# A change to a kernel

A Trainium2 kernel in Tile. Each change is traced through the code before it is run; then its result is given, and at the end why.

## The inputs

The reference program's inputs, by name, type and shape:

~~~text
L0_attn_x: float32 [4, 1024, 256]
L0_attn_norm_scale: float32 [256]
L0_attn_w_in: float32 [256, 1024]
L0_attn_conv_w: float32 [4, 1, 512]
L0_attn_conv_b: float32 [512]
L0_attn_A_log: float32 [512, 16]
L0_attn_D: float32 [512]
L0_attn_w_xproj: float32 [512, 48]
L0_attn_w_dt: float32 [16, 512]
L0_attn_b_dt: float32 [512]
L0_attn_w_out: float32 [512, 256]
L0_ffn_norm_weight: float32 [256]
L0_ffn_router_w: float32 [8, 256]
L0_ffn_sw1: float32 [256, 1024]
L0_ffn_sb1: float32 [1024]
L0_ffn_sw2: float32 [1024, 256]
L0_ffn_sb2: float32 [256]
L0_ffn_ew1: float32 [8, 256, 1024]
L0_ffn_eb1: float32 [8, 1024]
L0_ffn_ew2: float32 [8, 1024, 256]
L0_ffn_eb2: float32 [8, 256]
~~~

## The kernel

This version passes the check below.

~~~python
from contextlib import ExitStack
import concourse.bass as bass
import concourse.tile as tile
from concourse import mybir
from concourse.masks import make_identity
from concourse._compat import with_exitstack
F32 = mybir.dt.float32
AF = mybir.ActivationFunctionType
ALU = mybir.AluOpType
AX = mybir.AxisListType
P = 128
NSEQ, SEQ, D = 4, 1024, 256
DI = 2 * D
N = 16
R = 16
K = 4
H = 1024
E = 8
TOPK = 2
TC = 512
NCH = SEQ // TC
TT = TC // P
KD = D // P
KB = DI // P
HB = H // P
NPROJ = R + 2 * N
CW, CB, CD, CDT, CA = 0, K, K + 1, K + 2, K + 3
NCHAN = K + 3 + N
SHARED = E
@with_exitstack
def mamba_moe_kernel(
    ctx: ExitStack,
    tc: tile.TileContext,
    x: bass.AP,
    norms: bass.AP,
    w_in: bass.AP,
    chan: bass.AP,
    w_xproj: bass.AP,
    w_dt: bass.AP,
    w_out: bass.AP,
    router: bass.AP,
    b1: bass.AP,
    b2: bass.AP,
    sw1: bass.AP,
    sw2: bass.AP,
    ew1: bass.AP,
    ew2: bass.AP,
    out: bass.AP,
):
    nc = tc.nc
    const = ctx.enter_context(tc.tile_pool(name="const", bufs=1))
    small = ctx.enter_context(tc.tile_pool(name="small", bufs=3))
    one = ctx.enter_context(tc.tile_pool(name="one", bufs=1))
    two = ctx.enter_context(tc.tile_pool(name="two", bufs=2))
    hid = ctx.enter_context(tc.tile_pool(name="hid", bufs=HB + HB // 2))
    ps_mix = ctx.enter_context(tc.tile_pool(name="ps_mix", bufs=4, space=bass.MemoryType.PSUM))
    ps_up = ctx.enter_context(tc.tile_pool(name="ps_up", bufs=2, space=bass.MemoryType.PSUM))
    ps_dn = ctx.enter_context(tc.tile_pool(name="ps_dn", bufs=2, space=bass.MemoryType.PSUM))
    def load_x(b, c):
        t = two.tile([P, TT, D], F32, tag="x", name=f"x_{b}_{c}")
        nc.sync.dma_start(t, x[b, c * TC : (c + 1) * TC, :].rearrange("(t p) d -> p t d", p=P))
        return t
    first_x = load_x(0, 0)
    norms_sb = const.tile([P, 2, KD], F32, tag="norms", name="norms_sb")
    nc.sync.dma_start(norms_sb, norms)
    w_in_sb = const.tile([P, KD, 2 * DI], F32, tag="w_in", name="w_in_sb")
    nc.sync.dma_start(w_in_sb, w_in.rearrange("(k p) m -> p k m", p=P))
    chan_sb = const.tile([P, KB, NCHAN], F32, tag="chan", name="chan_sb")
    nc.sync.dma_start(chan_sb, chan.rearrange("(k p) m -> p k m", p=P))
    w_xp_sb = const.tile([P, KB, NPROJ], F32, tag="w_xp", name="w_xp_sb")
    nc.sync.dma_start(w_xp_sb, w_xproj.rearrange("(k p) m -> p k m", p=P))
    w_dt_sb = const.tile([R, DI], F32, tag="w_dt", name="w_dt_sb")
    nc.sync.dma_start(w_dt_sb, w_dt)
    w_out_sb = const.tile([P, KB, D], F32, tag="w_out", name="w_out_sb")
    nc.sync.dma_start(w_out_sb, w_out.rearrange("(k p) m -> p k m", p=P))
    router_sb = const.tile([P, KD, E], F32, tag="router", name="router_sb")
    nc.sync.dma_start(router_sb, router.rearrange("(k p) e -> p k e", p=P))
    b1_sb = const.tile([P, E + 1, HB], F32, tag="b1", name="b1_sb")
    nc.sync.dma_start(b1_sb, b1)
    b2_sb = const.tile([E + 1, D], F32, tag="b2", name="b2_sb")
    nc.sync.dma_start(b2_sb, b2)
    ident = const.tile([P, P], F32, tag="ident", name="ident")
    make_identity(nc, ident)
    before = const.tile([P, E, E], F32, tag="before", name="before")
    nc.gpsimd.memset(before, 1.0)
    nc.gpsimd.affine_select(
        out=before,
        in_=before,
        pattern=[[1, E], [-1, E]],
        compare_op=ALU.is_gt,
        fill=0.0,
        base=0,
        channel_multiplier=0,
    )
    a_sb = chan_sb[:, :, CA : CA + N]
    nc.scalar.activation(a_sb, a_sb, AF.Exp)
    nc.vector.tensor_scalar(a_sb, a_sb, -1.0, None, ALU.mult)
    state = const.tile([P, KB, N], F32, tag="state", name="state")
    halo = const.tile([P, KB, K - 1], F32, tag="halo", name="halo")
    def rsqrt(v, eps, name):
        ve = small.tile([P, TT], F32, tag="ve", name=f"ve_{name}")
        nc.vector.tensor_scalar(ve, v, eps, None, ALU.add)
        ln = small.tile([P, TT], F32, tag="ln", name=f"ln_{name}")
        nc.scalar.activation(ln, ve, AF.Ln)
        y = small.tile([P, TT], F32, tag="y0", name=f"y0_{name}")
        nc.scalar.activation(y, ln, AF.Exp, scale=-0.5)
        t = small.tile([P, TT], F32, tag="nt", name=f"nt_{name}")
        nc.vector.tensor_tensor(t, y, y, ALU.mult)
        nc.vector.tensor_tensor(t, t, ve, ALU.mult)
        nc.vector.tensor_scalar(t, t, -0.5, 1.5, ALU.mult, ALU.add)
        r = small.tile([P, TT], F32, tag="rstd", name=f"rstd_{name}")
        nc.vector.tensor_tensor(r, y, t, ALU.mult)
        return r
    def stats(src, name):
        mv = small.tile([P, TT, 2], F32, tag="mv", name=f"mv_{name}")
        for t in range(TT):
            st = small.tile([P, 6], F32, tag="bnst", name=f"bnst_{name}_{t}")
            nc.vector.bn_stats(st, src[:, t, :])
            nc.vector.bn_aggr(mv[:, t, :], st)
        return mv
    def rms_rstd(src, eps, name):
        mv = stats(src, name)
        ms = small.tile([P, TT], F32, tag="ms", name=f"ms_{name}")
        nc.vector.tensor_tensor(ms, mv[:, :, 0], mv[:, :, 0], ALU.mult)
        nc.vector.tensor_tensor(ms, ms, mv[:, :, 1], ALU.add)
        return rsqrt(ms, eps, name)
    def normed_T(src, rstd, which, dst, name):
        hn = one.tile([P, TT, D], F32, tag="hn", name=f"hn_{name}")
        for t in range(TT):
            nc.vector.tensor_scalar(hn[:, t, :], src[:, t, :], rstd[:, t : t + 1], None, ALU.mult)
        for k in range(KD):
            pt = ps_mix.tile([P, TC], F32, tag="mix", name=f"pt_{name}_{k}")
            for t in range(TT):
                nc.tensor.transpose(
                    pt[:, t * P : (t + 1) * P], hn[:, t, k * P : (k + 1) * P], ident
                )
            nc.scalar.activation(
                dst[:, k, :], pt, AF.Identity, scale=norms_sb[:, which, k : k + 1]
            )
    def layernorm(src, dst, name):
        mv = stats(src, name)
        rstd = rsqrt(mv[:, :, 1], 1e-5, name)
        for t in range(TT):
            nc.vector.tensor_scalar(
                dst[:, t, :], src[:, t, :], mv[:, t, 0:1], rstd[:, t : t + 1],
                ALU.subtract, ALU.mult,
            )
    def mixer(b, xs_in, made):
        acc = two.tile([P, NCH * TT, D], F32, tag="acc", name=f"acc_{b}")
        x1T = two.tile([P, KD, SEQ], F32, tag="x1T", name=f"x1T_{b}")
        comb = two.tile([P, NCH * TT, E + 1], F32, tag="comb", name=f"comb_{b}")
        combT = one.tile([E + 1, SEQ], F32, tag="combT", name=f"combT_{b}")
        made[b] = (acc, x1T, comb, combT)
        nc.gpsimd.memset(comb[:, :, E : E + 1], 1.0)
        for c in range(NCH):
            s = f"{b}_{c}"
            x_sb = xs_in.pop((b, c))
            nxt = (b, c + 1) if c + 1 < NCH else (b + 1, 0)
            if nxt[0] < NSEQ:
                xs_in[nxt] = load_x(*nxt)
            rstd = rms_rstd(x_sb, 1e-5, f"r1_{s}")
            hT = one.tile([P, KD, TC], F32, tag="hT", name=f"hT_{s}")
            normed_T(x_sb, rstd, 0, hT, f"n1_{s}")
            yield
            xpad = one.tile([P, KB, K - 1 + TC], F32, tag="xpad", name=f"xpad_{s}")
            res = one.tile([P, KB, TC], F32, tag="res", name=f"res_{s}")
            if c == 0:
                nc.gpsimd.memset(xpad[:, :, 0 : K - 1], 0.0)
            else:
                nc.gpsimd.tensor_copy(xpad[:, :, 0 : K - 1], halo)
            for m in range(2 * KB):
                pi = ps_mix.tile([P, TC], F32, tag="mix", name=f"pi_{s}_{m}")
                for k in range(KD):
                    nc.tensor.matmul(
                        pi, lhsT=w_in_sb[:, k, m * P : (m + 1) * P], rhs=hT[:, k, :],
                        start=(k == 0), stop=(k == KD - 1),
                    )
                if m < KB:
                    nc.scalar.copy(xpad[:, m, K - 1 :], pi)
                else:
                    sg = two.tile([P, TC], F32, tag="sg", name=f"sg_{s}_{m}")
                    nc.scalar.activation(sg, pi, AF.Sigmoid)
                    nc.vector.tensor_tensor(res[:, m - KB, :], pi, sg, ALU.mult)
                yield
            if c + 1 < NCH:
                nc.gpsimd.tensor_copy(halo, xpad[:, :, TC:])
            xs = one.tile([P, KB, TC], F32, tag="xs", name=f"xs_{s}")
            for k in range(KB):
                xk = xs[:, k, :]
                nc.vector.tensor_scalar(
                    xk, xpad[:, k, 0:TC], chan_sb[:, k, CW : CW + 1], chan_sb[:, k, CB : CB + 1],
                    ALU.mult, ALU.add,
                )
                for j in range(1, K):
                    nc.vector.scalar_tensor_tensor(
                        xk, xpad[:, k, j : j + TC], chan_sb[:, k, CW + j : CW + j + 1], xk,
                        ALU.mult, ALU.add,
                    )
                sg = two.tile([P, TC], F32, tag="sg", name=f"sgc_{s}_{k}")
                nc.scalar.activation(sg, xk, AF.Sigmoid)
                nc.vector.tensor_tensor(xk, xk, sg, ALU.mult)
                yield
            pp = ps_mix.tile([NPROJ, TC], F32, tag="mix", name=f"pp_{s}")
            for k in range(KB):
                nc.tensor.matmul(
                    pp, lhsT=w_xp_sb[:, k, :], rhs=xs[:, k, :], start=(k == 0), stop=(k == KB - 1)
                )
            proj = one.tile([NPROJ, TC], F32, tag="proj", name=f"proj_{s}")
            nc.scalar.copy(proj, pp)
            delta = one.tile([P, KB, TC], F32, tag="delta", name=f"delta_{s}")
            y = one.tile([P, KB, TC], F32, tag="y", name=f"y_{s}")
            for k in range(KB):
                pz = ps_mix.tile([P, TC], F32, tag="mix", name=f"pz_{s}_{k}")
                nc.tensor.matmul(
                    pz, lhsT=w_dt_sb[:, k * P : (k + 1) * P], rhs=proj[0:R, :], start=True, stop=True
                )
                bdt = chan_sb[:, k, CDT : CDT + 1]
                dk = delta[:, k, :]
                za = two.tile([P, TC], F32, tag="sp_e", name=f"za_{s}_{k}")
                nc.scalar.activation(za, pz, AF.Abs, bias=bdt)
                nc.vector.tensor_scalar(dk, pz, bdt, 0.0, ALU.add, ALU.max)
                nc.scalar.activation(za, za, AF.Exp, scale=-1.0)
                u = two.tile([P, TC], F32, tag="sp_u", name=f"u_{s}_{k}")
                nc.vector.tensor_scalar(u, za, 1.0, None, ALU.add)
                lu = two.tile([P, TC], F32, tag="sg", name=f"lu_{s}_{k}")
                nc.scalar.activation(lu, u, AF.Ln)
                nc.vector.scalar_tensor_tensor(u, u, 1.0, za, ALU.subtract, ALU.subtract)
                nc.gpsimd.tensor_tensor(lu, lu, u, ALU.subtract)
                nc.gpsimd.tensor_tensor(dk, dk, lu, ALU.add)
                nc.vector.tensor_scalar(
                    y[:, k, :], xs[:, k, :], chan_sb[:, k, CD : CD + 1], None, ALU.mult
                )
                nc.gpsimd.tensor_tensor(xs[:, k, :], xs[:, k, :], dk, ALU.mult)
                yield
            for n in range(N):
                bc = []
                for row in (R + n, R + N + n):
                    pb = ps_mix.tile([P, TC], F32, tag="mix", name=f"pb_{s}_{row}")
                    nc.tensor.matmul(
                        pb, lhsT=ident[0:NPROJ, row : row + 1].to_broadcast([NPROJ, P]), rhs=proj,
                        start=True, stop=True,
                    )
                    bc.append(pb)
                for k in range(KB):
                    da = two.tile([P, TC], F32, tag="da", name=f"da_{s}_{n}_{k}")
                    nc.scalar.activation(
                        da, delta[:, k, :], AF.Exp, scale=chan_sb[:, k, CA + n : CA + n + 1]
                    )
                    db = two.tile([P, TC], F32, tag="db", name=f"db_{s}_{n}_{k}")
                    nc.vector.tensor_tensor(db, xs[:, k, :], bc[0], ALU.mult)
                    hs = two.tile([P, TC], F32, tag="hs", name=f"hs_{s}_{n}_{k}")
                    st = state[:, k, n : n + 1]
                    nc.vector.tensor_tensor_scan(
                        hs, da, db, 0.0 if c == 0 else st, ALU.mult, ALU.add
                    )
                    if c + 1 < NCH:
                        nc.gpsimd.tensor_copy(st, hs[:, TC - 1 : TC])
                    hc = two.tile([P, TC], F32, tag="hc", name=f"hc_{s}_{n}_{k}")
                    nc.vector.tensor_tensor(hc, hs, bc[1], ALU.mult)
                    nc.gpsimd.tensor_tensor(y[:, k, :], y[:, k, :], hc, ALU.add)
                    yield
            for k in range(KB):
                nc.gpsimd.tensor_tensor(y[:, k, :], y[:, k, :], res[:, k, :], ALU.mult)
            summed = one.tile([P, TT, D], F32, tag="summed", name=f"summed_{s}")
            for t in range(TT):
                po = ps_mix.tile([P, D], F32, tag="mix", name=f"po_{s}_{t}")
                for k in range(KB):
                    nc.tensor.matmul(
                        po, lhsT=y[:, k, t * P : (t + 1) * P], rhs=w_out_sb[:, k, :],
                        start=(k == 0), stop=(k == KB - 1),
                    )
                nc.vector.scalar_tensor_tensor(
                    summed[:, t, :], x_sb[:, t, :], 2.0, po, ALU.mult, ALU.add
                )
                yield
            tiles = slice(c * TT, (c + 1) * TT)
            x1 = acc[:, tiles, :]
            layernorm(summed, x1, f"l1_{s}")
            yield
            rstd = rms_rstd(x1, 1e-8, f"r2_{s}")
            normed_T(x1, rstd, 1, x1T[:, :, c * TC : (c + 1) * TC], f"n2_{s}")
            yield
            pr = ps_mix.tile([P, TT, E], F32, tag="mix", name=f"pr_{s}")
            for t in range(TT):
                for k in range(KD):
                    nc.tensor.matmul(
                        pr[:, t, :],
                        lhsT=x1T[:, k, c * TC + t * P : c * TC + (t + 1) * P],
                        rhs=router_sb[:, k, :],
                        start=(k == 0), stop=(k == KD - 1),
                    )
            probs = small.tile([P, TT, E], F32, tag="probs", name=f"probs_{s}")
            nc.scalar.activation(probs, pr, AF.Sigmoid)
            full = [P, TT, E, E]
            other = probs.unsqueeze(2).to_broadcast(full)
            own = probs.unsqueeze(3).to_broadcast(full)
            ahead = one.tile(full, F32, tag="ahead", name=f"ahead_{s}")
            tie = one.tile(full, F32, tag="tie", name=f"tie_{s}")
            nc.vector.tensor_tensor(ahead, other, own, ALU.is_gt)
            nc.vector.tensor_tensor(tie, other, own, ALU.is_equal)
            nc.vector.tensor_tensor(tie, tie, before.unsqueeze(1).to_broadcast(full), ALU.mult)
            nc.vector.tensor_tensor(ahead, ahead, tie, ALU.add)
            rank = small.tile([P, TT, E], F32, tag="rank", name=f"rank_{s}")
            nc.vector.tensor_reduce(rank, ahead, AX.X, ALU.add)
            nc.vector.scalar_tensor_tensor(
                rank, rank, float(TOPK), probs, ALU.is_lt, ALU.mult
            )
            den = small.tile([P, TT], F32, tag="den", name=f"den_{s}")
            nc.vector.tensor_reduce(den, rank, AX.X, ALU.add)
            nc.vector.tensor_scalar(den, den, 1e-6, None, ALU.add)
            rden = small.tile([P, TT], F32, tag="rden", name=f"rden_{s}")
            nc.vector.reciprocal(rden, den)
            nc.vector.tensor_tensor(
                comb[:, tiles, 0:E], rank, rden.unsqueeze(2).to_broadcast([P, TT, E]), ALU.mult
            )
            pc = ps_mix.tile([E + 1, TC], F32, tag="mix", name=f"pc_{s}")
            for t in range(TT):
                nc.tensor.transpose(
                    pc[:, t * P : (t + 1) * P], comb[:, c * TT + t, :], ident
                )
            nc.scalar.copy(combT[:, c * TC : (c + 1) * TC], pc)
            yield
    def load_expert(b, e):
        w1 = two.tile([P, KD, H], F32, tag="w1", name=f"w1_{b}_{e}")
        w2 = two.tile([P, HB, D], F32, tag="w2", name=f"w2_{b}_{e}")
        nc.sync.dma_start(w1, (sw1 if e == SHARED else ew1[e]).rearrange("(k p) h -> p k h", p=P))
        nc.sync.dma_start(w2, (sw2 if e == SHARED else ew2[e]).rearrange("(k p) o -> p k o", p=P))
        return w1, w2
    order = [SHARED, *range(E)]
    def experts(b, made):
        acc, x1T, comb, combT = made.pop(b)
        units = [(e, c) for e in order for c in range(NCH)]
        weights = {}
        def up(e, c, some, hidden):
            w1 = weights[e][0]
            for m in some:
                pu = ps_up.tile([P, TC], F32, tag="up", name=f"pu_{b}_{e}_{c}_{m}")
                for k in range(KD):
                    nc.tensor.matmul(
                        pu, lhsT=w1[:, k, m * P : (m + 1) * P], rhs=x1T[:, k, c * TC : (c + 1) * TC],
                        start=(k == 0), stop=(k == KD - 1),
                    )
                h = hid.tile([P, TC], F32, tag="h", name=f"h_{b}_{e}_{c}_{m}")
                nc.scalar.activation(h, pu, AF.Relu, bias=b1_sb[:, e, m : m + 1])
                hidden.append(h)
                yield
        def down(e, c, hidden):
            w2 = weights[e][1]
            for t in range(TT):
                tok = c * TT + t
                pd = ps_dn.tile([P, D], F32, tag="dn", name=f"pd_{b}_{e}_{tok}")
                for m in range(HB):
                    nc.tensor.matmul(
                        pd, lhsT=hidden[m][:, t * P : (t + 1) * P], rhs=w2[:, m, :],
                        start=(m == 0), stop=(m == HB - 1 and e != SHARED),
                    )
                if e == SHARED:
                    nc.tensor.matmul(
                        pd, lhsT=combT[:, tok * P : (tok + 1) * P], rhs=b2_sb, start=False, stop=True
                    )
                    nc.vector.tensor_tensor(acc[:, tok, :], acc[:, tok, :], pd, ALU.add)
                else:
                    nc.vector.scalar_tensor_tensor(
                        acc[:, tok, :], pd, comb[:, tok, e : e + 1], acc[:, tok, :],
                        ALU.mult, ALU.add,
                    )
                yield
        half = HB // 2
        weights[order[0]] = load_expert(b, order[0])
        hidden = []
        yield from up(*units[0], range(half), hidden)
        for i, (e, c) in enumerate(units):
            if c == 0 and e != order[-1]:
                nxt = order[order.index(e) + 1]
                weights[nxt] = load_expert(b, nxt)
            yield from up(e, c, range(half, HB), hidden)
            ahead = []
            if i + 1 < len(units):
                yield from up(*units[i + 1], range(half), ahead)
            yield from down(e, c, hidden)
            hidden = ahead
        for c in range(NCH):
            o = acc[:, c * TT : (c + 1) * TT, :]
            layernorm(o, o, f"l2_{b}_{c}")
            nc.sync.dma_start(
                out[b, c * TC : (c + 1) * TC, :].rearrange("(t p) d -> p t d", p=P), o
            )
            yield
    xs_in, made = {(0, 0): first_x}, {}
    n_mixer = sum(1 for _ in mixer(0, xs_in, made))
    n_experts = len(order) * NCH * (HB + TT) + NCH
    for b in range(NSEQ):
        side = mixer(b + 1, xs_in, made) if b + 1 < NSEQ else iter(())
        due = 0.0
        for _ in experts(b, made):
            due += n_mixer / (n_experts - 2 * NCH)
            while due >= 1.0:
                due -= 1.0
                next(side, None)
        for _ in side:
            pass
def kernel(**inputs):
    import numpy as np
    import concourse.bacc as bacc
    from concourse.bass_utils import run_bass_kernel_spmd as run
    a = {k: np.asarray(v) for k, v in inputs.items()}
    m = {k[len("L0_attn_") :]: v for k, v in a.items() if k.startswith("L0_attn_")}
    f = {k[len("L0_ffn_") :]: v for k, v in a.items() if k.startswith("L0_ffn_")}
    def column(v):
        return v.reshape(-1, 1)
    arrays = {
        "x": m["x"],
        "norms": np.stack([m["norm_scale"], f["norm_weight"]]).reshape(2, KD, P).transpose(2, 0, 1),
        "w_in": m["w_in"],
        "chan": np.concatenate(
            [
                m["conv_w"].reshape(K, DI).T,
                column(m["conv_b"]),
                column(m["D"]),
                column(m["b_dt"]),
                m["A_log"],
            ],
            axis=1,
        ),
        "w_xproj": m["w_xproj"],
        "w_dt": m["w_dt"],
        "w_out": m["w_out"],
        "router": f["router_w"].T,
        "b1": np.concatenate([f["eb1"], f["sb1"].reshape(1, H)]).reshape(E + 1, HB, P).transpose(2, 0, 1),
        "b2": np.concatenate([f["eb2"], f["sb2"].reshape(1, D)]),
        "sw1": f["sw1"],
        "sw2": f["sw2"],
        "ew1": f["ew1"],
        "ew2": f["ew2"],
    }
    arrays = {f"in_{k}": np.ascontiguousarray(v) for k, v in arrays.items()}
    nc = bacc.Bacc("TRN2", target_bir_lowering=False, num_devices=1)
    args = [
        nc.dram_tensor(k, v.shape, mybir.dt.from_np(v.dtype), kind="ExternalInput").ap()
        for k, v in arrays.items()
    ]
    out = nc.dram_tensor("out", (NSEQ, SEQ, D), F32, kind="ExternalOutput").ap()
    with tile.TileContext(nc) as tc:
        mamba_moe_kernel(tc, *args, out)
    r = run(nc, [arrays], core_ids=[0])
    return r.results[0]["out"]
~~~

## The check

Each version is built for the chip and then run in the instruction-level simulator with its race detector on. The run must end, and the outputs must be finite and agree with the reference within bounds. A version can fail by a data race, a semaphore race, a deadlock, NaN or inf, wrong values, a read of memory that it has not written, or a refusal by the build. The simulator fills memory that was never written with NaN and refuses most reads of bytes that still belong to an earlier tile. Tile gives a tile its slot at its first write; tiles of one tag take their slots in the order in which the code first writes them, while other ready work may be reordered; a deadlock over slots is found when the kernel is built. The race detector takes semaphore waits and drains, with what follows from them, as order. Queue order serves between TensorE's matmuls and transposes, except in the row-tile case below; on another engine it does not order a compute instruction's write after an earlier compute instruction's read, whatever the distance. It also counts as data races, when nothing orders them, two engines on one PSUM bank and 32-partition quadrant, reads included; two matmuls from different row tiles of one tiling mode into one bank and quadrant; and two Pool instructions in which different Q7 cores both read or both write the same 16 partitions, the cores being counted from each operand's start partition. A wait on an engine's compute instruction covers its earlier compute instructions. Most reads of SBUF or PSUM bytes last written under another tensor's name are refused, padding included.

## Change 1, to the kernel above

~~~diff
--- before.py
+++ after.py
@@ -27,6 +27,12 @@
 CW, CB, CD, CDT, CA = 0, K, K + 1, K + 2, K + 3
 NCHAN = K + 3 + N
 SHARED = E
+BS = 256
+BT = BS // P
+NB = SEQ * TOPK // BS + E - 1
+NS = NB * BS
+ST = NCH * TT
+I32, U32 = mybir.dt.int32, mybir.dt.uint32
 @with_exitstack
 def mamba_moe_kernel(
     ctx: ExitStack,
@@ -49,10 +55,11 @@
 ):
     nc = tc.nc
     const = ctx.enter_context(tc.tile_pool(name="const", bufs=1))
-    small = ctx.enter_context(tc.tile_pool(name="small", bufs=3))
+    small = ctx.enter_context(tc.tile_pool(name="small", bufs=2))
     one = ctx.enter_context(tc.tile_pool(name="one", bufs=1))
     two = ctx.enter_context(tc.tile_pool(name="two", bufs=2))
     hid = ctx.enter_context(tc.tile_pool(name="hid", bufs=HB + HB // 2))
+    dram = ctx.enter_context(tc.tile_pool(name="dram", bufs=2, space=bass.MemoryType.DRAM))
     ps_mix = ctx.enter_context(tc.tile_pool(name="ps_mix", bufs=4, space=bass.MemoryType.PSUM))
     ps_up = ctx.enter_context(tc.tile_pool(name="ps_up", bufs=2, space=bass.MemoryType.PSUM))
     ps_dn = ctx.enter_context(tc.tile_pool(name="ps_dn", bufs=2, space=bass.MemoryType.PSUM))
@@ -75,8 +82,6 @@
     nc.sync.dma_start(w_out_sb, w_out.rearrange("(k p) m -> p k m", p=P))
     router_sb = const.tile([P, KD, E], F32, tag="router", name="router_sb")
     nc.sync.dma_start(router_sb, router.rearrange("(k p) e -> p k e", p=P))
-    b1_sb = const.tile([P, E + 1, HB], F32, tag="b1", name="b1_sb")
-    nc.sync.dma_start(b1_sb, b1)
     b2_sb = const.tile([E + 1, D], F32, tag="b2", name="b2_sb")
     nc.sync.dma_start(b2_sb, b2)
     ident = const.tile([P, P], F32, tag="ident", name="ident")
@@ -92,6 +97,20 @@
         base=0,
         channel_multiplier=0,
     )
+    upper = const.tile([P, P], F32, tag="upper", name="upper")
+    ones = const.tile([P, P], F32, tag="ones", name="ones")
+    nc.gpsimd.memset(ones, 1.0)
+    nc.gpsimd.memset(upper, 1.0)
+    nc.gpsimd.affine_select(
+        out=upper, in_=upper, pattern=[[1, P]], compare_op=ALU.is_gt, fill=0.0, base=0,
+        channel_multiplier=-1,
+    )
+    steps_i = const.tile([P, NB], I32, tag="steps_i", name="steps_i")
+    nc.gpsimd.iota(steps_i, pattern=[[1, NB]], base=0, channel_multiplier=0)
+    steps = const.tile([P, NB], F32, tag="steps", name="steps")
+    nc.vector.tensor_copy(steps, steps_i)
+    thresholds = const.tile([P, SEQ // BS], F32, tag="thresholds", name="thresholds")
+    nc.vector.tensor_scalar(thresholds, steps[:, 0 : SEQ // BS], float(BS), None, ALU.mult)
     a_sb = chan_sb[:, :, CA : CA + N]
     nc.scalar.activation(a_sb, a_sb, AF.Exp)
     nc.vector.tensor_scalar(a_sb, a_sb, -1.0, None, ALU.mult)
@@ -124,8 +143,9 @@
         nc.vector.tensor_tensor(ms, mv[:, :, 0], mv[:, :, 0], ALU.mult)
         nc.vector.tensor_tensor(ms, ms, mv[:, :, 1], ALU.add)
         return rsqrt(ms, eps, name)
-    def normed_T(src, rstd, which, dst, name):
-        hn = one.tile([P, TT, D], F32, tag="hn", name=f"hn_{name}")
+    def normed_T(src, rstd, which, dst, name, hn=None):
+        if hn is None:
+            hn = one.tile([P, TT, D], F32, tag="rowset", name=f"hn_{name}")
         for t in range(TT):
             nc.vector.tensor_scalar(hn[:, t, :], src[:, t, :], rstd[:, t : t + 1], None, ALU.mult)
         for k in range(KD):
@@ -147,10 +167,12 @@
             )
     def mixer(b, xs_in, made):
         acc = two.tile([P, NCH * TT, D], F32, tag="acc", name=f"acc_{b}")
-        x1T = two.tile([P, KD, SEQ], F32, tag="x1T", name=f"x1T_{b}")
+        x1T = one.tile([P, KD, SEQ], F32, tag="x1T", name=f"x1T_{b}")
         comb = two.tile([P, NCH * TT, E + 1], F32, tag="comb", name=f"comb_{b}")
         combT = one.tile([E + 1, SEQ], F32, tag="combT", name=f"combT_{b}")
-        made[b] = (acc, x1T, comb, combT)
+        rank = one.tile([P, ST, E], F32, tag="rank", name=f"rank_{b}")
+        normed = one.tile([P, ST, D], F32, tag="normed", name=f"normed_{b}")
+        rows = dram.tile([NS, D], F32, tag="rows", name=f"rows_{b}")
         nc.gpsimd.memset(comb[:, :, E : E + 1], 1.0)
         for c in range(NCH):
             s = f"{b}_{c}"
@@ -261,7 +283,7 @@
                     yield
             for k in range(KB):
                 nc.gpsimd.tensor_tensor(y[:, k, :], y[:, k, :], res[:, k, :], ALU.mult)
-            summed = one.tile([P, TT, D], F32, tag="summed", name=f"summed_{s}")
+            summed = one.tile([P, TT, D], F32, tag="rowset", name=f"summed_{s}")
             for t in range(TT):
                 po = ps_mix.tile([P, D], F32, tag="mix", name=f"po_{s}_{t}")
                 for k in range(KB):
@@ -278,7 +300,9 @@
             layernorm(summed, x1, f"l1_{s}")
             yield
             rstd = rms_rstd(x1, 1e-8, f"r2_{s}")
-            normed_T(x1, rstd, 1, x1T[:, :, c * TC : (c + 1) * TC], f"n2_{s}")
+            normed_T(
+                x1, rstd, 1, x1T[:, :, c * TC : (c + 1) * TC], f"n2_{s}", normed[:, tiles, :]
+            )
             yield
             pr = ps_mix.tile([P, TT, E], F32, tag="mix", name=f"pr_{s}")
             for t in range(TT):
@@ -300,18 +324,19 @@
             nc.vector.tensor_tensor(tie, other, own, ALU.is_equal)
             nc.vector.tensor_tensor(tie, tie, before.unsqueeze(1).to_broadcast(full), ALU.mult)
             nc.vector.tensor_tensor(ahead, ahead, tie, ALU.add)
-            rank = small.tile([P, TT, E], F32, tag="rank", name=f"rank_{s}")
-            nc.vector.tensor_reduce(rank, ahead, AX.X, ALU.add)
+            place = rank[:, tiles, :]
+            nc.vector.tensor_reduce(place, ahead, AX.X, ALU.add)
+            taken = small.tile([P, TT, E], F32, tag="taken", name=f"taken_{s}")
             nc.vector.scalar_tensor_tensor(
-                rank, rank, float(TOPK), probs, ALU.is_lt, ALU.mult
+                taken, place, float(TOPK), probs, ALU.is_lt, ALU.mult
             )
             den = small.tile([P, TT], F32, tag="den", name=f"den_{s}")
-            nc.vector.tensor_reduce(den, rank, AX.X, ALU.add)
+            nc.vector.tensor_reduce(den, taken, AX.X, ALU.add)
             nc.vector.tensor_scalar(den, den, 1e-6, None, ALU.add)
             rden = small.tile([P, TT], F32, tag="rden", name=f"rden_{s}")
             nc.vector.reciprocal(rden, den)
             nc.vector.tensor_tensor(
-                comb[:, tiles, 0:E], rank, rden.unsqueeze(2).to_broadcast([P, TT, E]), ALU.mult
+                comb[:, tiles, 0:E], taken, rden.unsqueeze(2).to_broadcast([P, TT, E]), ALU.mult
             )
             pc = ps_mix.tile([E + 1, TC], F32, tag="mix", name=f"pc_{s}")
             for t in range(TT):
@@ -320,66 +345,190 @@
                 )
             nc.scalar.copy(combT[:, c * TC : (c + 1) * TC], pc)
             yield
-    def load_expert(b, e):
-        w1 = two.tile([P, KD, H], F32, tag="w1", name=f"w1_{b}_{e}")
-        w2 = two.tile([P, HB, D], F32, tag="w2", name=f"w2_{b}_{e}")
-        nc.sync.dma_start(w1, (sw1 if e == SHARED else ew1[e]).rearrange("(k p) h -> p k h", p=P))
-        nc.sync.dma_start(w2, (sw2 if e == SHARED else ew2[e]).rearrange("(k p) o -> p k o", p=P))
-        return w1, w2
-    order = [SHARED, *range(E)]
+        full = [P, ST, E]
+        both = one.tile(full, F32, tag="both", name=f"both_{b}")
+        nc.vector.tensor_scalar(both, rank, float(TOPK), None, ALU.is_lt)
+        first = one.tile(full, F32, tag="first", name=f"first_{b}")
+        nc.vector.tensor_scalar(first, rank, 1.0, None, ALU.is_lt)
+        second = one.tile(full, F32, tag="second", name=f"second_{b}")
+        nc.vector.tensor_tensor(second, both, first, ALU.subtract)
+        sofar = one.tile([P, ST + 1, E], F32, tag="sofar", name=f"sofar_{b}")
+        nc.gpsimd.memset(sofar[:, 0, :], 0.0)
+        for t in range(ST):
+            nc.gpsimd.tensor_tensor(sofar[:, t + 1, :], sofar[:, t, :], both[:, t, :], ALU.add)
+        pq = ps_mix.tile([P, ST + 1, E], F32, tag="mix", name=f"pq_{b}")
+        nc.tensor.matmul(pq, lhsT=ones, rhs=sofar, start=True, stop=False)
+        nc.tensor.matmul(pq[:, 0:ST, :], lhsT=upper, rhs=both, start=False, stop=True)
+        counts = one.tile([P, E], F32, tag="counts", name=f"counts_{b}")
+        nc.vector.tensor_copy(counts, pq[:, ST, :])
+        steps4 = [P, E, SEQ // BS]
+        over = one.tile(steps4, F32, tag="over", name=f"over_{b}")
+        nc.vector.tensor_tensor(
+            over, counts.unsqueeze(2).to_broadcast(steps4),
+            thresholds.unsqueeze(1).to_broadcast(steps4), ALU.is_gt,
+        )
+        blocks = one.tile([P, E], F32, tag="blocks", name=f"blocks_{b}")
+        nc.vector.tensor_reduce(blocks, over, AX.X, ALU.add)
+        ee = one.tile([P, E, E], F32, tag="ee", name=f"ee_{b}")
+        nc.vector.tensor_tensor(ee, before, blocks.unsqueeze(1).to_broadcast([P, E, E]), ALU.mult)
+        base = one.tile([P, E], F32, tag="base", name=f"base_{b}")
+        nc.vector.tensor_reduce(base, ee, AX.X, ALU.add)
+        ends = one.tile([P, E], F32, tag="ends", name=f"ends_{b}")
+        nc.vector.tensor_tensor(ends, base, blocks, ALU.add)
+        eb = [P, NB, E - 1]
+        past = one.tile(eb, F32, tag="past", name=f"past_{b}")
+        nc.vector.tensor_tensor(
+            past, steps.unsqueeze(2).to_broadcast(eb),
+            ends[:, 0 : E - 1].unsqueeze(1).to_broadcast(eb), ALU.is_ge,
+        )
+        whose_f = one.tile([P, NB], F32, tag="whose_f", name=f"whose_f_{b}")
+        nc.vector.tensor_reduce(whose_f, past, AX.X, ALU.add)
+        whose = two.tile([P, NB], I32, tag="whose", name=f"whose_{b}")
+        nc.vector.tensor_copy(whose, whose_f)
+        row = one.tile(full, F32, tag="row", name=f"row_{b}")
+        nc.vector.scalar_tensor_tensor(
+            row, base.unsqueeze(1).to_broadcast(full), float(BS), pq[:, 0:ST, :], ALU.mult, ALU.add
+        )
+        at, weight = [], []
+        for i, mask in enumerate((first, second)):
+            m = one.tile(full, F32, tag="m_row", name=f"m_row_{b}_{i}")
+            nc.vector.tensor_tensor(m, mask, row, ALU.mult)
+            r = one.tile([P, ST], F32, tag="r_f", name=f"r_f_{b}_{i}")
+            nc.vector.tensor_reduce(r, m, AX.X, ALU.add)
+            ri = two.tile([P, ST], I32, tag=f"at{i}", name=f"at{i}_{b}")
+            nc.vector.tensor_copy(ri, r)
+            at.append(ri)
+            m = one.tile(full, F32, tag="m_row", name=f"m_w_{b}_{i}")
+            nc.vector.tensor_tensor(m, mask, comb[:, :, 0:E], ALU.mult)
+            w = two.tile([P, ST], F32, tag=f"weight{i}", name=f"weight{i}_{b}")
+            nc.vector.tensor_reduce(w, m, AX.X, ALU.add)
+            weight.append(w)
+        yield
+        scatters = []
+        for t in range(ST):
+            for ri in at:
+                ins = nc.gpsimd.indirect_dma_start(
+                    rows[:, :], bass.IndirectOffsetOnAxis(ri[:, t : t + 1].bitcast(U32), 0),
+                    normed[:, t, :], None,
+                ).ins
+                for other in scatters:
+                    tc.declare_no_dep(ins, other, reason="no two choices share a row")
+                scatters.append(ins)
+            yield
+        made[b] = (acc, x1T, comb, combT, rows, scatters, whose, at, weight)
+    def load_weights(w1_of, w2_of, b1_of, name):
+        w1 = two.tile([P, KD, H], F32, tag="w1", name=f"w1_{name}")
+        w2 = two.tile([P, HB, D], F32, tag="w2", name=f"w2_{name}")
+        wb = two.tile([P, HB], F32, tag="wb", name=f"wb_{name}")
+        nc.sync.dma_start(w1, w1_of.rearrange("(k p) h -> p k h", p=P))
+        nc.sync.dma_start(wb, b1_of)
+        nc.sync.dma_start(w2, w2_of.rearrange("(k p) o -> p k o", p=P))
+        return w1, w2, wb
     def experts(b, made):
-        acc, x1T, comb, combT = made.pop(b)
-        units = [(e, c) for e in order for c in range(NCH)]
-        weights = {}
-        def up(e, c, some, hidden):
-            w1 = weights[e][0]
+        acc, x1T, comb, combT, rows, scatters, whose, at, weight = made.pop(b)
+        results = dram.tile([NS, D], F32, tag="results", name=f"results_{b}")
+        units = [(SHARED, c) for c in range(SEQ // BS)] + [(None, j) for j in range(NB)]
+        def weights_of(u):
+            e, j = units[u]
+            if e is not None:
+                return load_weights(sw1, sw2, b1[:, SHARED, :], f"{b}_s") if j == 0 else None
+            who = nc.sync.value_load(whose[0:1, j : j + 1], min_val=0, max_val=E - 1)
+            one_of = bass.ds(who, 1)
+            return load_weights(
+                ew1[one_of].rearrange("e d h -> (e d) h"),
+                ew2[one_of].rearrange("e h o -> (e h) o"),
+                b1[:, one_of, :].rearrange("p e k -> p (e k)"),
+                f"{b}_{j}",
+            )
+        def rows_of(u):
+            e, j = units[u]
+            if e is not None:
+                return x1T[:, :, j * BS : (j + 1) * BS]
+            xb = two.tile([P, BT, D], F32, tag="xb", name=f"xb_{b}_{j}")
+            ins = nc.sync.dma_start(
+                xb, rows[j * BS : (j + 1) * BS, :].rearrange("(t p) d -> p t d", p=P)
+            ).ins
+            for scatter in scatters:
+                tc.add_manual_dep(
+                    ins, scatter.name,
+                    mybir.DependencyInfo(mybir.DependencyClass.Sync, mybir.DependencyReason.DATA),
+                    reason="rows of any scatter",
+                )
+            xT = two.tile([P, KD, BS], F32, tag="xT", name=f"xT_{b}_{j}")
+            pt = ps_up.tile([P, KD, BS], F32, tag="up", name=f"pbt_{b}_{j}")
+            for k in range(KD):
+                for t in range(BT):
+                    nc.tensor.transpose(
+                        pt[:, k, t * P : (t + 1) * P], xb[:, t, k * P : (k + 1) * P], ident
+                    )
+            for k in range(KD):
+                nc.scalar.activation(
+                    xT[:, k, :], pt[:, k, :], AF.Identity, scale=norms_sb[:, 1, k : k + 1]
+                )
+            return xT
+        def up(u, w, xT, some, hidden):
             for m in some:
-                pu = ps_up.tile([P, TC], F32, tag="up", name=f"pu_{b}_{e}_{c}_{m}")
+                pu = ps_up.tile([P, BS], F32, tag="up", name=f"pu_{b}_{u}_{m}")
                 for k in range(KD):
                     nc.tensor.matmul(
-                        pu, lhsT=w1[:, k, m * P : (m + 1) * P], rhs=x1T[:, k, c * TC : (c + 1) * TC],
+                        pu, lhsT=w[0][:, k, m * P : (m + 1) * P], rhs=xT[:, k, :],
                         start=(k == 0), stop=(k == KD - 1),
                     )
-                h = hid.tile([P, TC], F32, tag="h", name=f"h_{b}_{e}_{c}_{m}")
-                nc.scalar.activation(h, pu, AF.Relu, bias=b1_sb[:, e, m : m + 1])
+                h = hid.tile([P, BS], F32, tag="h", name=f"h_{b}_{u}_{m}")
+                nc.scalar.activation(h, pu, AF.Relu, bias=w[2][:, m : m + 1])
                 hidden.append(h)
                 yield
-        def down(e, c, hidden):
-            w2 = weights[e][1]
-            for t in range(TT):
-                tok = c * TT + t
-                pd = ps_dn.tile([P, D], F32, tag="dn", name=f"pd_{b}_{e}_{tok}")
+        def down(u, w, hidden):
+            e, j = units[u]
+            if e is None:
+                rb = two.tile([P, BT, D], F32, tag="rb", name=f"rb_{b}_{j}")
+            for t in range(BT):
+                pd = ps_dn.tile([P, D], F32, tag="dn", name=f"pd_{b}_{u}_{t}")
                 for m in range(HB):
                     nc.tensor.matmul(
-                        pd, lhsT=hidden[m][:, t * P : (t + 1) * P], rhs=w2[:, m, :],
-                        start=(m == 0), stop=(m == HB - 1 and e != SHARED),
-                    )
-                if e == SHARED:
+                        pd, lhsT=hidden[m][:, t * P : (t + 1) * P],
+                        rhs=w[1][:, m, :],
+                        start=(m == 0), stop=(m == HB - 1 and e is None),
+                    )
+                if e is not None:
+                    tok = j * BT + t
                     nc.tensor.matmul(
                         pd, lhsT=combT[:, tok * P : (tok + 1) * P], rhs=b2_sb, start=False, stop=True
                     )
                     nc.vector.tensor_tensor(acc[:, tok, :], acc[:, tok, :], pd, ALU.add)
                 else:
+                    nc.scalar.copy(rb[:, t, :], pd)
+                yield
+            if e is None:
+                nc.sync.dma_start(
+                    results[j * BS : (j + 1) * BS, :].rearrange("(t p) d -> p t d", p=P), rb
+                )
+        half = HB // 2
+        w, xT = weights_of(0), rows_of(0)
+        hidden = []
+        yield from up(0, w, xT, range(half), hidden)
+        for u in range(len(units)):
+            if u + 1 < len(units):
+                w_next = weights_of(u + 1) or w
+            yield from up(u, w, xT, range(half, HB), hidden)
+            ahead = []
+            if u + 1 < len(units):
+                xT = rows_of(u + 1)
+                yield from up(u + 1, w_next, xT, range(half), ahead)
+            yield from down(u, w, hidden)
+            hidden, w = ahead, w_next
+        for c in range(NCH):
+            for t in range(c * TT, (c + 1) * TT):
+                for i in range(TOPK):
+                    got = two.tile([P, D], F32, tag=f"got{i}", name=f"got{i}_{b}_{t}")
+                    nc.gpsimd.indirect_dma_start(
+                        got, None, results[:, :],
+                        bass.IndirectOffsetOnAxis(at[i][:, t : t + 1].bitcast(U32), 0),
+                    )
                     nc.vector.scalar_tensor_tensor(
-                        acc[:, tok, :], pd, comb[:, tok, e : e + 1], acc[:, tok, :],
-                        ALU.mult, ALU.add,
-                    )
-                yield
-        half = HB // 2
-        weights[order[0]] = load_expert(b, order[0])
-        hidden = []
-        yield from up(*units[0], range(half), hidden)
-        for i, (e, c) in enumerate(units):
-            if c == 0 and e != order[-1]:
-                nxt = order[order.index(e) + 1]
-                weights[nxt] = load_expert(b, nxt)
-            yield from up(e, c, range(half, HB), hidden)
-            ahead = []
-            if i + 1 < len(units):
-                yield from up(*units[i + 1], range(half), ahead)
-            yield from down(e, c, hidden)
-            hidden = ahead
-        for c in range(NCH):
+                        acc[:, t, :], got, weight[i][:, t : t + 1], acc[:, t, :], ALU.mult, ALU.add
+                    )
+                yield
             o = acc[:, c * TT : (c + 1) * TT, :]
             layernorm(o, o, f"l2_{b}_{c}")
             nc.sync.dma_start(
@@ -388,12 +537,12 @@
             yield
     xs_in, made = {(0, 0): first_x}, {}
     n_mixer = sum(1 for _ in mixer(0, xs_in, made))
-    n_experts = len(order) * NCH * (HB + TT) + NCH
+    n_experts = (SEQ // BS + NB) * (HB + BT) + ST + NCH
     for b in range(NSEQ):
         side = mixer(b + 1, xs_in, made) if b + 1 < NSEQ else iter(())
         due = 0.0
         for _ in experts(b, made):
-            due += n_mixer / (n_experts - 2 * NCH)
+            due += n_mixer / (n_experts - ST - 2 * NCH)
             while due >= 1.0:
                 due -= 1.0
                 next(side, None)
~~~

### Trace

1. The hunks, in order.
- Constants: BS=256, BT=2, NB=1024·2/256+8−1=15, NS=3840, ST=8.
- `small` goes from 3 to 2 slots; a DRAM pool `dram` with `bufs=2` is added.
- `b1_sb` is removed; biases come per unit as `wb`.
- New constants `upper`, `ones`, `steps_i`, `steps`, `thresholds`.
- `normed_T` accepts a caller's `hn`; its own tile moves to tag `rowset`.
- `x1T` moves to `one`; new `rank`, `normed` and DRAM `rows` [3840, 256]; `made[b]` moves to the end of `mixer`.
- `summed` joins `rowset`.
- The second norm writes `normed[:, tiles, :]`.
- `rank` is kept per sequence; `taken` is new.
- Routing arithmetic through PSUM `pq`, 16 scatters into `rows`, then 4 shared and 15 routed units, DRAM `results`, gathers `got0`, `got1`.
- New pacing counts.

2. Does SBUF hold it? Bytes per partition, each tag padded to 32:
- `const`: 32+8192+384+768+2048+4096+64+1024+512+256+512+512+64+64+32+256+64 = 18880.
- `small`: ten tags of 32 and two of 128 give 576, twice: 1152.
- `one`: `rowset` 4096, `hT` 4096, `xpad` 8256, four of 8192, `proj` 2048, `ahead`/`tie` 2048, `combT` 4096, `x1T` 8192, `normed` 8192 = 73792; routing tiles 2880; total 76672.
- `two`: 4096+8192+288+7·2048+16384+32+3·2048+2·1024+64+64+64 = 51712, twice: 103424.
- `hid`: 12·1024 = 12288.
The sum is 212416. The Trainium skill, "SBUF — State Buffer", gives about 208 KiB usable, 212992 bytes. It fits by a few hundred bytes, a thin margin against an approximate limit. PSUM stays at 4+2+2 banks: `pt` [P,2,256] is 2048 bytes and `pq` is 288.

3. Can the fewer slots deadlock? Each `small` tag is written and consumed between two yields, so at most one tile per tag is live; `mv` and `rstd` in `layernorm` are different tags. In `rowset`, `hn_n1` is last read by its transposes, long before `summed`. `summed` is last read by `layernorm(summed, x1, ...)` before the next chunk's `hn`. The second norm no longer takes a `rowset` slot. No cycle arises here.

4. `x1T` has one slot now. `experts(b)` reads it in units 0 to 3 only, roughly the first 40 of 238 yields (19·10+8+2 = 200 by `n_experts`; the generator yields 152 up, 38 down, 8 gather and 2 final steps, so 200 is right and 238 is wrong). `mixer(b+1)` first writes `x1T` after about 88 of its steps (1+8+4+4+64+4+1 and the norm), at a rate near 187/188 per expert yield. The readers are traced first, so the slot frees in time.

5. Weight slots: `w1`, `w2` and `wb` have 2 each. The shared set lives through units 0 to 3. At u=3 `weights_of(4)` takes the second slot. At u=4 `weights_of(5)` needs the first, whose last reader is `down(3, ...)`, traced in the trip before. At u=17 the load for unit 18 follows `down(16, ...)` in the same way. `hid` peaks at 8+4 = 12 tiles, equal to its slots.

6. The count matmuls. `matmul(pq, lhsT=ones, rhs=sofar, start=True)` writes all 72 columns, and `matmul(pq[:, 0:ST, :], lhsT=upper, rhs=both, start=False)` adds onto columns whose written-bits are set. `upper[k, m]` is 1 for m−k>0, so `pq[m, t, e]` is the count in earlier tiles plus earlier partitions, a unique position within expert e. `pq[:, 8, :]` is the total. `sofar[:, 0, :]` is memset and rows 1 to 8 are written by the loop. Both readers of `pq` are on VectorE, each with one PSUM input, and GpSimd touches SBUF only.

7. Are the indices in range? `blocks[e]` counts thresholds 0, 256, 512, 768 below `counts[e]`, which is ceil(count/256). The counts sum to 2048, so the blocks sum to at most 8+7 = 15 = NB. `base` is the exclusive prefix through `before`, and `row = base·256 + position` stays below 3840. The tie-break makes ranks distinct, so `first` and `second` select one expert each and no two choices share a row. `whose` counts 7 ends and lies in 0..7, matching `max_val=E - 1`.

8. Ordering around `rows`. `declare_no_dep` drops scatter-to-scatter edges only, and step 7 shows their rows are disjoint. The Trainium skill, "DMA: Bandwidth & Descriptors", states that a DMA reading an earlier DMA's data must follow its completion semaphore. `add_manual_dep(ins, scatter.name, ... Sync ...)` is issued for all 16 scatters on every `xb` load and supplies that wait. How the detector sizes an indirect write's footprint, the Trainium skill does not say.

9. Who writes the bytes that `xb` reads? The only writers of `rows_{b}` are the scatters: 8 tiles × 2 choices × 128 partitions = 2048 rows. No memset or fill of `rows` appears in the diff. The readers are `dma_start(xb, rows[j * BS : (j + 1) * BS, :] ...)` for j = 0..14, which is all 3840 rows. So 3840−2048 = 1792 rows are read and never written, whatever the routing. With a first count of 250, block 0 holds rows 0–249 and rows 250–255 are unwritten, so the very first load meets them. With perfect counts of 256, blocks 0–7 are full and blocks 8–14 are wholly unwritten. The load is a plain DMA with a static pattern and has no mask. This is a read of unwritten memory in sequence 0 on every schedule.

10. What follows if that load is let through? The unwritten rows arrive as NaN in `xb`, pass through the transposes into `pt` and `xT` as token columns, then into `pu`, `h`, `pd` and `rb`. The gathers use `at[i]`, which names written rows only, so `acc` could stay finite while NaN sits in intermediates. At b=2, the 1792 unscattered rows of `rows_2` are unwritten in the same way. The same fault is met again.

11. Remaining places. `results` is written in full by 15 stores of `rb` before the gathers, which Tile orders as ordinary readers. `whose`, `at` and `weight` have 2 slots, enough for `experts(b)` beside `mixer(b+1)`. `normed` and `rank` are fully written over both chunks before routing reads them. The bias term `combT`·`b2_sb` is still added once, in the shared units, with tok = j·2+t covering 0..7. The 60 `value_load` calls need registers; their allocation is builder behaviour outside the printed lines.

12. Weighing. The space sum passes narrowly, no slot cycle was found, and the index arithmetic is sound. The certain fault is step 9: the `xb` loads cover 1792 rows of `rows_0` that nothing wrote. A NaN report from the same bytes is the nearest alternative, and a build refusal over the thin space margin or a race report on the scatters is only possible. The forecast is a failure by a read of memory that was never written, at an `xb` load of the first sequence.

Verdict before the run: it reads memory that it has not written, or goes out of bounds (chance of passing: 12 in 100).

### Result

The version produced NaN or inf.

~~~text
NonfiniteError: rows_0_128 has 56320 nan elements, 85.9375%
~~~

## Trying a fix

Step 9 found it. The message's 56320 elements are 85.9375% of 65536, one 256 by 256 `xb` load, so 220 of its 256 rows hold NaN and 36 were scattered. Every row needs a write before the scatters; `normed`, idle then, supplies zeros without more SBUF.

~~~diff
--- before.py
+++ after.py
@@ -175,4 +175,13 @@
         rows = dram.tile([NS, D], F32, tag="rows", name=f"rows_{b}")
         nc.gpsimd.memset(comb[:, :, E : E + 1], 1.0)
+        nc.gpsimd.memset(normed[:, 0 : 3 * BT, :], 0.0)
+        fills = []
+        for j in range(0, NB, 3):
+            fills.append(
+                nc.sync.dma_start(
+                    rows[j * BS : (j + 3) * BS, :].rearrange("(t p) d -> p t d", p=P),
+                    normed[:, 0 : 3 * BT, :],
+                ).ins
+            )
         for c in range(NCH):
             s = f"{b}_{c}"
@@ -414,4 +423,10 @@
                 for other in scatters:
                     tc.declare_no_dep(ins, other, reason="no two choices share a row")
+                for fill in fills:
+                    tc.add_manual_dep(
+                        ins, fill.name,
+                        mybir.DependencyInfo(mybir.DependencyClass.Sync, mybir.DependencyReason.DATA),
+                        reason="rows are zeroed before any scatter",
+                    )
                 scatters.append(ins)
             yield
~~~

Five stores of 768 rows cover all 3840 rows of each sequence. Each scatter waits for all five, and each `xb` load for all 16 scatters. No space is added. `normed` now takes its slot earlier, after scatters already traced, so no slot cycle is expected. The main risks are a race report over the unordered scatters and a fault in code past the first failing load. Chance of passing: 68 in 100.

The patched version passed the check.

The run confirms that five stores of zeros per sequence end the fault; the patched version was not run on a chip. This is a cure. The cause's "Every row needs a write before the scatters" is too wide: an unscattered row needs one only before its `xb` load. The stores are repeated each sequence, and `normed` is taken earlier, so its memset must wait until the previous sequence's scatters have read the tile. The added scatter edges, 80 in each sequence, were not tested alone.

## Why change 1 failed

The check decides: a plain DMA load such as that of `xb` must find every byte it reads written, padding included. Before the change `up` read `x1T` straight from SBUF, where every column had been written, and there was no padding.

Harm on a chip is unsettled and not run. The gathers fetch scattered rows only, and the up and down matmuls keep tokens apart. But the Trainium skill, "TensorE: Matmul & The Clock Gate", describes a transpose as a matmul against the identity; whether a non-finite padding row reaches its neighbours that way stays open here.

The trace in hindsight. The trace was right in cause and place. The run reported the unwritten rows as NaN, which step 12 called "the nearest alternative".

Step 4 has two false numbers, without effect. "about 88 of its steps" should be 86 yields before the write. "187/188" should be 185/188, from 2 × 88 + 1 + 8.

The first result settles the build's side of the space margin and of the `value_load` registers: the build passed. Step 10's "`acc` could stay finite" guessed that transposes do not spread NaN; not run. The loads of `rows_2` were not reached, and the patched version zeroes `rows_2` before its loads. The pass also brought no race report on the scatters, which step 12 held possible.

To carry over. When a change scatters rows into a padded DRAM buffer and reads it back in fixed blocks, count rows written against rows read. Check that the remainder is filled before the load that reads it.
